# A change to a kernel

A Trainium2 kernel in raw Bass. Each change is traced through the code before it is run; then its result is given, and at the end why.

## The inputs

From the reference program:

~~~python
kernel_name = 'mk_flamingo_gated_d4_seqx_r8_4bab1d'
~~~

The reference program's inputs, by name, type and shape:

~~~text
x: float32 [16, 128, 128]
ctx_1024: float32 [16, 128, 128]
itok_SxS2_0_2016: int32 [128, 128]
g_xattn: float32 [4]
g_ffn: float32 [4]
L0_xattn_Wg: float32 [128, 8]
L0_xattn_bg: float32 [8]
L0_xattn_W1: float32 [8, 128, 512]
L0_xattn_b1: float32 [8, 512]
L0_xattn_W2: float32 [8, 512, 128]
L0_xattn_b2: float32 [8, 128]
L0_ffn_w1: float32 [512, 128]
L0_ffn_b1: float32 [512]
L0_ffn_w2: float32 [128, 512]
L0_ffn_b2: float32 [128]
L1_xattn_Wq: float32 [128, 128]
L1_xattn_Wk: float32 [128, 128]
L1_xattn_Wv: float32 [128, 128]
L1_xattn_Wo: float32 [128, 128]
L1_ffn_sel_w: float32 [1024, 128]
L1_ffn_sel_b: float32 [1024]
L1_ffn_comp_w: float32 [8, 128, 128]
L1_ffn_comp_b: float32 [8, 128]
L2_xattn_igate_w: float32 [8, 384]
L2_xattn_igate_b: float32 [8]
L2_xattn_fgate_w: float32 [8, 384]
L2_xattn_fgate_b: float32 [8]
L2_xattn_rpe: float32 [2017, 128]
L2_xattn_ln_w: float32 [128]
L2_xattn_ln_b: float32 [128]
L2_ffn_router_w: float32 [8, 128]
L2_ffn_w1: float32 [8, 128, 512]
L2_ffn_b1: float32 [8, 512]
L2_ffn_w2: float32 [8, 512, 128]
L2_ffn_b2: float32 [8, 128]
L3_xattn_Wq: float32 [128, 128]
L3_xattn_Wk: float32 [128, 128]
L3_xattn_Wv: float32 [128, 128]
L3_xattn_gru_wi: float32 [384, 128]
L3_xattn_gru_wh: float32 [384, 128]
L3_xattn_gru_bi: float32 [384]
L3_xattn_gru_bh: float32 [384]
L3_xattn_slot_norm_w: float32 [128]
L3_xattn_input_norm_w: float32 [128]
L3_ffn_W1: float32 [512, 128]
L3_ffn_b1: float32 [512]
L3_ffn_W2: float32 [128, 512]
L3_ffn_b2: float32 [128]
~~~

## The kernel

This version passes the check below. Parts that the changes do not touch are left out, as marked.

~~~python
import concourse.bass as bass
from concourse import mybir
from contextlib import ExitStack
B, S, D = 16, 128, 128
T = B * S
CW = 512
NCH = T // CW
BC = CW // S
E, F = 8, 512
FT = F // 128
NH1, HD1 = 16, D // 16
BLK, NBLK = 64, S // 64
NC = 8
NH2, HD2 = 8, D // 8
HALF = B // 2
CAP = int(S * 2.0 / E) + 1
ITERS = 3
LAYERS = 8
NEG = -1.0e30
LN_EXP = "natural_log_exp_and_others"
COLS = [("l0x_b1", E * FT), ("l0f_b1", FT), ("l0f_b2", 1), ("l1f_sel_b", NC), ("l1f_comp_b", NC),
        ("ln_w", 1), ("ln_b", 1), ("l2f_b1", E * FT), ("l2f_b2", E), ("gru_bi", 3), ("gru_bh", 3),
        ("slot_w", 1), ("input_w", 1), ("l3f_b1", FT), ("l3f_b2", 1)]
COL_AT = {}
for _n, _w in COLS:
    COL_AT[_n] = (sum(w for _, w in COLS[:len(COL_AT)]), _w)
NCOL = sum(w for _, w in COLS)
def flamingo_kernel(nc, ins, out, stop=LAYERS):
    f32, bf16, f16, f8, i32 = (mybir.dt.float32, mybir.dt.bfloat16, mybir.dt.float16,
                               mybir.dt.float8e4, mybir.dt.int32)
    ALU, ACT, AX = mybir.AluOpType, mybir.ActivationFunctionType, mybir.AxisListType.X
    ADD, SUB, MUL, MAX, MIN = ALU.add, ALU.subtract, ALU.mult, ALU.max, ALU.min
    with ExitStack() as ctx:
        def sb(name, shape, dt=f32):
            return ctx.enter_context(nc.sbuf_tensor(name, shape, dt))
        def sem(name):
            return ctx.enter_context(nc.semaphore(name))
        xT = sb("xT", [D, T])
        nT = sb("nT", [D, T])
        cT = sb("cT", [D, T])
        big = sb("big", [128, 20480])
        wA = big[:, 0:2 * E * F]
        work = big[:, 2 * E * F:20480]
        pe = sb("pe", [128, S * D])
        wcols = sb("wcols", [128, NCOL])
        consts = sb("consts", [128, 5 * 128 + NH1 + 2 * NH2 + CAP])
        rows = sb("rows", [128, LAYERS + E + 2 * NH2])
        ctx_w = sb("ctx_w", [D, E + 2 * NH2])
        l0x_b2 = sb("l0x_b2", [E, D])
        l1x_w = sb("l1x_w", [D, 4 * D])
        l1f_w = sb("l1f_w", [D, 2 * NC * D])
        gate_w = sb("gate_w", [D, 3 * 2 * NH2])
        l2f_wr = sb("l2f_wr", [D, E])
        idx = sb("idx", [128, S], i32)
# ... lines 55 to 60 left out
        gkv = sb("gkv", [128, B * 2 * NH2])
        ones = sb("ones", [128, 128])
# ... lines 63 to 69 left out
        ps = ctx.enter_context(nc.psum_tensor("ps", [128, 8 * 512], f32))
        def bank(n, w=512):
            return ps[:, 512 * n:512 * n + w]
        def col(name, j=0):
            at = COL_AT[name][0] + j
            return wcols[:, at:at + 1]
# ... lines 76 to 78 left out
        maskneg = consts[:, 384:512]
        centre_w = consts[:, 512:640]
        hm16 = consts[:, 640:640 + NH1]
        hm8 = consts[:, 640 + NH1:640 + NH1 + NH2]
        every8 = consts[:, 640 + NH1 + NH2:640 + NH1 + 2 * NH2]
        places = consts[:, 640 + NH1 + 2 * NH2:640 + NH1 + 2 * NH2 + CAP]
        l0f_w1 = work[:, 11264:11264 + F]
        l0f_w2 = work[:, 11776:11776 + F]
        l3x_w = wA[:, 0:3 * D]
        gru_w = wA[:, 3 * D:9 * D]
        l3f_w = wA[:, 9 * D:9 * D + 2 * F]
        tern = wA[:, 9 * D + 2 * F:9 * D + 3 * F].bitcast(f16)
        def cs(c):
            return slice(c * CW, (c + 1) * CW)
        def tok(b):
            return slice(b * S, (b + 1) * S)
        LOADS = {"const": 1, "cols": 3, "gate": 1, "ctx": 2, "l0f": 2, "l1x": 1, "l1f": 1, "l2x": 1, "l2f": 1, "l3": 3}
        LOADS.update({"x0": 1, "x1": 1})
        LOADS.update({"experts%d" % j: 8 if stop > 5 else 4 for j in range(E // 2)})
        s_load = {k: sem("load_" + k) for k in LOADS}
        s_idx = sem("idx_loaded")
        s_gather = sem("rows_gathered")
        s_out = sem("out_stored")
        s_set = sem("constants_set")
        s_g = sem("gates_ready")
        s_x = sem("x_updated")
        s_cen = sem("ln_centred")
        s_sq = sem("ln_squared")
        s_var = sem("ln_var")
        s_rstd = sem("ln_rstd")
        s_norm = sem("ln_normed")
# ... lines 110 to 113 left out
        s_pool = sem("pool_chain")
        def loaded(eng, k, n=None):
            eng.wait_ge(s_load[k], 16 * (n or LOADS[k]))
        block = ctx.enter_context(nc.Block())
        class Chain:
            def __init__(self, eng, s):
                self.eng, self.s, self.n = eng, s, 0
            def __call__(self, ins):
                self.n += 1
                ins.then_inc(self.s, 1)
                self.eng.wait_ge(self.s, self.n)
        def sems(layer, names):
            return {k: sem(layer + "_" + k) for k in names.split()}
        MOE = "w_hi w16 logit exp_in exp comb combT_ps combT up act lo down acc out_ps"
        M0 = sems("moe0", MOE)
        F1 = sems("ffn1", "w2q up act down o16")
        A2 = sems("attn2", "vset k_ps v_ps k low v kblk s exp_in exp fill filled pv o")
        F3 = sems("ffn3", "sel comp take best cand picked")
        X4 = sems("mlstm", "ctx_w gkv peT_ps peT_dve peT_act gate_ps absf lnf logf csum_ps aT_ps a cm "
                  "cmT_ps mld emx ones qblk_act qblk_dve khop_ps khop_act khop_dve cmblk qk d_ps d c h_ps h vin rs hn ht_ps y")
        M5 = sems("moe5", "logit exp_in exp score scT_ps sel sel_ps ntok_ps ntok onehot gval xg_ps xg xg_lo gT_ps gT "
                  "up act down y ytok_ps ytok out_ps")
        X6 = sems("slot", "csq pn side_ps side sq var rstd s_ps ein e attn "
                  "u_ps rinv u rz_ps g_ps rz t n slots")
        F7 = sems("ffn7", "sum thr tern up act lo lo_pool down")
        ORDER = [("cen", 0), ("cen", 1), ("var", 0), ("cen", 2), ("var", 1), ("cen", 3), ("var", 2), ("var", 3)]
        CEN = (4, 0, 0, 0, 4, 0, 3, 0)
        VAR = (2, 4, 6, 6, 0, 6, 0, 4)
        SPLIT = (0, 7)
        def pe_norm(te, i):
            if i == 0:
                loaded(te, "const")
            if i == 4:
                te.wait_ge(F3["best"], NC * NCH // 2)
                te.wait_ge(F3["cand"], NC * NCH // 2)
            for part, c in ORDER:
                n = NCH * i + c
                if part == "cen":
                    if i == 0:
                        loaded(te, "x1" if c else "x0")
                    else:
                        te.wait_ge(s_x, NCH * (i - 1) + c + 1)
                    te.matmul(bank(CEN[i] + c), centre_w, xT[:, cs(c)], start=True, stop=True).then_inc(s_cen, 1)
                else:
                    te.wait_ge(s_sq, n + 1)
                    if c >= 2:
                        te.wait_ge(s_rstd, n - 1)
                    te.matmul(bank(VAR[i] + c % 2), mean_w, nT[:, cs(c)], start=True, stop=True).then_inc(s_var, 1)
            te.wait_ge(s_norm, NCH * (i + 1))
        def act_norm(act, link, i):
            if i == 0:
                act.wait_ge(s_set, 4)
            for part, c in ORDER:
                n = NCH * i + c
                if part == "cen":
                    act.wait_ge(s_cen, n + 1)
                    act.activation(nT[:, cs(c)], bank(CEN[i] + c), ACT.Square).then_inc(s_sq, 1)
                else:
                    act.wait_ge(s_var, n + 1)
                    link(act.activation(nT[:, cs(c)], bank(VAR[i] + c % 2), ACT.Ln, bias=eps5[:]))
                    act.activation(nT[:, cs(c)], nT[:, cs(c)], ACT.Exp, scale=-0.5).then_inc(s_rstd, 1)
        def dve_norm(dve, i):
            for c in range(NCH):
                n = NCH * i + c
                dve.wait_ge(s_rstd, n + 1)
                dve.tensor_tensor(nT[:, cs(c)], bank(CEN[i] + c), nT[:, cs(c)], MUL).then_inc(s_norm, 1)
                if i in SPLIT:
                    m = NCH * SPLIT.index(i) + c
                    dve.wait_ge(s_norm, n + 1)
                    dve.tensor_copy(x16[:, c, 0, :], nT[:, cs(c)]).then_inc(s_hi, 1)
                    dve.wait_ge(s_hi, m + 1)
                    dve.tensor_tensor(x16[:, c, 1, :], nT[:, cs(c)], x16[:, c, 0, :], SUB).then_inc(s_lo, 1)
        W_UP = 64.0
# ... lines 187 to 191 left out
        PARTS = ((0, 0), (1, 0), (0, 1))
# ... lines 193 to 195 left out
        def sm(at, n=B * E):
            return small[:, at:at + n]
        def be(ap):
            return ap.rearrange("p (b e) -> p b e", e=E)
# ... lines 200 to 203 left out
        def per_b(ap):
            return ap.unsqueeze(2).to_broadcast([128, B, E])
        def dve_first_parts(dve, link):
            loaded(dve, "experts0", 4)
            dve.tensor_scalar(w16[:, 0, 0, :], stage[:, 0, :], W_UP, None, MUL).then_inc(M0["w_hi"], 1)
            dve_w_lo(dve, 0)
        def dve_w_lo(dve, e):
            dve.wait_ge(M0["w_hi"], e + 1)
            dve.scalar_tensor_tensor(w16[:, e, 1, :], stage[:, e % 4, :], W_UP, w16[:, e, 0, :], MUL, SUB).then_inc(M0["w16"], 1)
        def act_w_hi(act, e):
            loaded(act, "experts%d" % (e // 2), 4)
            act.activation(w16[:, e, 0, :], stage[:, e % 4, :], ACT.Copy, scale=W_UP).then_inc(M0["w_hi"], 1)
# ... lines 216 to 246 left out
        def pe_down(te, k):
            te.wait_ge(M0["lo"], FT * (k + 1))
            if k >= 2:
                te.wait_ge(M0["acc"], k - 1)
            for t in range(BC):
                for f in range(FT):
                    for n, (a, b) in enumerate(PARTS):
                        mm = te.matmul(bank(4 + k % 2)[:, t * D:(t + 1) * D], h16[:, k % 2, a, f, t * S:(t + 1) * S],
                                       w16[:, k % E, b, F + f * D:F + (f + 1) * D],
                                       start=(f == 0 and n == 0), stop=(f == FT - 1 and n == 2))
            mm.then_inc(M0["down"], 1)
        def pe_moe_out(te, c):
            te.wait_ge(M0["acc"], E * (c + 1))
            te.wait_ge(M0["combT"], c + 1)
            if c:
                te.wait_ge(s_x, c)
            loaded(te, "cols")
            for t in range(BC):
                dst = bank(6)[:, t * S:(t + 1) * S]
                te.matmul(dst, l0x_b2[:], combT[:, tok(c * BC + t)], start=True, stop=False)
                mm = te.matmul(dst, acc[:, t, :], ident, start=False, stop=True)
            mm.then_inc(M0["out_ps"], 1)
# ... lines 269 to 289 left out
        def dve_moe_lo(dve, k):
            for f in range(FT):
                dve.wait_ge(M0["act"], FT * k + f + 1)
                dve.tensor_tensor(h16[:, k % 2, 1, f, :], h32[:, f, :], h16[:, k % 2, 0, f, :], SUB).then_inc(M0["lo"], 1)
# ... lines 294 to 315 left out
        def dve_moe_out(dve, c):
            dve.wait_ge(M0["out_ps"], c + 1)
            dve.scalar_tensor_tensor(xT[:, cs(c)], bank(6), gt[:, 0:1], xT[:, cs(c)], MUL, ADD).then_inc(s_x, 1)
        def pe_layer0(te):
            pe_norm(te, 0)
            pe_moe(te)
        def act_layer0(act, link):
            act_norm(act, link, 0)
            act_moe(act)
# ... lines 325 to 327 left out
            dve.tensor_tensor(ctx_w[:, E:], gate_w[:, 2 * NH2:4 * NH2], gate_w[:, 4 * NH2:6 * NH2], ADD).then_inc(X4["ctx_w"], 1)
# ... lines 329 to 336 left out
            dve.tensor_tensor(gkv[:].rearrange("p (b g) -> p b g", b=B), ctx_ps[:, :, E:], gb, ADD).then_inc(X4["gkv"], 1)
# ... lines 338 to 361 left out
        def pe_layer1(te):
            pe_norm(te, 1)
            loaded(te, "l0f")
            for c in range(NCH + 1):
                if c < NCH:
                    for f in range(FT):
                        if c:
                            te.wait_ge(F1["act"], FT * (c - 1) + f + 1)
                        te.matmul(bank(f), l0f_w1[:, f * 128:(f + 1) * 128], nT[:, cs(c)],
                                  start=True, stop=True).then_inc(F1["up"], 1)
                        pe_turn_positions(te, FT * c + f)
                if c:
                    k = c - 1
                    te.wait_ge(F1["w2q"], 1)
                    te.wait_ge(F1["act"], FT * (k + 1))
                    if k >= 2:
                        te.wait_ge(F1["o16"], k - 1)
                    for f in range(FT):
                        mm = te.matmul(bank(4 + k % 2), w2q[:, f, :], hq[:, k % 2, f, :],
                                       start=(f == 0), stop=(f == FT - 1))
                    mm.then_inc(F1["down"], 1)
            te.wait_ge(X4["peT_dve"], PG // 2)
            te.wait_ge(X4["peT_act"], PG // 2)
        def act_layer1(act, link):
            act_norm(act, link, 1)
            loaded(act, "l0f")
            act.activation(w2q, l0f_w2.rearrange("p (t d) -> p t d", t=FT), ACT.Copy,
                           saturate=False).then_inc(F1["w2q"], 1)
            link(act.activation(bq16[:], col("l0f_b2"), ACT.Copy))
            link(act.activation(bq[:], bq16[:], ACT.Copy))
            for c in range(NCH + 1):
                if c < NCH:
                    for f in range(FT):
                        act.wait_ge(F1["up"], FT * c + f + 1)
                        if c >= 2:
                            act.wait_ge(F1["down"], c - 1)
                        act.activation(hq[:, c % 2, f, :], bank(f), ACT.Relu, bias=col("l0f_b1", f),
                                       saturate=False).then_inc(F1["act"], 1)
                        act.wait_ge(X4["peT_ps"], 2 * (FT * c + f) + 2)
                        act.activation(*turned(FT * c + f, 1), ACT.Copy).then_inc(X4["peT_act"], 1)
                if c:
                    k = c - 1
                    act.wait_ge(F1["down"], k + 1)
                    if k >= 2:
                        act.wait_ge(s_x, NCH + k - 1)
                    act.activation(o16[:, k % 2, :], bank(4 + k % 2), ACT.Identity, bias=bq[:]).then_inc(F1["o16"], 1)
        def dve_layer1(dve, link):
            dve_norm(dve, 1)
            for c in range(NCH + 1):
                if c < NCH:
                    for u in range(FT * c, FT * (c + 1)):
                        dve.wait_ge(X4["peT_ps"], 2 * u + 1)
                        dve.tensor_copy(*turned(u, 0)).then_inc(X4["peT_dve"], 1)
                if c:
                    k = c - 1
                    dve.wait_ge(F1["o16"], c)
                    dve.scalar_tensor_tensor(xT[:, cs(k)], o16[:, k % 2, :], gt[:, 1:2], xT[:, cs(k)], MUL, ADD).then_inc(s_x, 1)
        WEIGHT1 = 2.0
        VW = 2 * (HD1 + 1)
# ... lines 421 to 424 left out
        Q_SCALE = HD1 ** -0.5
# ... lines 426 to 428 left out
        rs = sm(32, NH1 * NBLK)
# ... lines 430 to 434 left out
        HH = NH1 // 2
        STEPS = 2 * B
        CS = 2 * BC
        TURNS = []
# ... lines 439 to 447 left out
        def fill_at(*what):
            return [w for _, w in TURNS].index(what) + 1
# ... lines 450 to 461 left out
            def fill(*what):
                n = fill_at(*what) - 1
                if n >= 2:
                    te.wait_ge(A2["filled"], n - 1)
                    last = TURNS[n - 2][1]
                    if last[0] == "q":
                        te.wait_ge(A2["low"], NCH + last[1] + 1)
                return bank(4 + n % 2)
# ... lines 470 to 517 left out
        def pool_layer2(pool, link):
            pool.wait_ge(s_x, NCH)
            link(pool.memset(wA[:, 0:B * NH1 * VW], 0.0))
            link(pool.memset(vext[0:64, :, :, HD1:HD1 + 1], 1.0))
            pool.memset(vext[64:128, :, :, VW - 1:VW], 1.0).then_inc(A2["vset"], 1)
            for b in range(1, B):
                pool.wait_ge(A2["low"], b // BC + 1)
                if b >= 2:
                    pool.wait_ge(A2["s"], 2 * (b - 1))
                spread_keys(pool, b).then_inc(A2["kblk"], 1)
        def spread_keys(eng, b):
            for r in range(2):
                ins_ = eng.tensor_tensor(kblk[:, b % 2, r, :, :], kT[:, r, tok(b)].unsqueeze(1).to_broadcast([128, NH1, S]),
                                         hm16.unsqueeze(2).to_broadcast([128, NH1, S]), MUL)
            return ins_
# ... lines 533 to 569 left out
        def dve_layer2(dve, link):
# ... lines 571 to 576 left out
            for t in range(STEPS + 6):
# ... lines 578 to 592 left out
                if 4 <= t < STEPS + 4 and t % 2 == 0:
# ... lines 594 to 601 left out
                    link(dve.scalar_tensor_tensor(o_b, pv[:, :, 1, 0:HD1], WEIGHT1,
                                                  rs2[:, :, 1:2].to_broadcast([128, NH1, HD1]), MUL, MUL))
                    dve.tensor_tensor(otok[:, a % BC, :].rearrange("p (h w) -> p h w", h=NH1), o_a, o_b, ADD).then_inc(A2["o"], 1)
                if t >= CS + 5 and (t - 5) % CS == 0:
                    c = (t - 5) // CS - 1
                    dve.wait_ge(A2["filled"], fill_at("y", c))
                    dve.tensor_tensor(xT[:, cs(c)], xT[:, cs(c)], y2, ADD).then_inc(s_x, 1)
        CW2 = 2 * CW
        val = work[:, 0:2 * CW2].rearrange("p (r n) -> p r n", r=2)
        cand = work[:, 2048:2048 + 2 * CW2].rearrange("p (r n) -> p r n", r=2)
        best = work[:, 4096:4096 + CW2]
        take = work[:, 5120:5120 + 2 * CW2].bitcast(i32).rearrange("p (r n) -> p r n", r=2)
        def pe_layer3(te):
            pe_norm(te, 3)
            loaded(te, "l1f")
            for k in range(NC * NCH // 2):
                n = NC - 1 - k % NC
                for w, first_bank, done in ((n, 0, "sel"), (NC + n, 4, "comp")):
                    if k >= 2:
                        te.wait_ge(F3["best" if done == "sel" else "cand"], k - 1)
                    for r in range(2):
                        mm = te.matmul(bank(first_bank + 2 * (k % 2) + r), l1f_w[:, w * D:(w + 1) * D],
                                       nT[:, cs(2 * (k // NC) + r)], start=True, stop=True)
                    mm.then_inc(F3[done], 1)
        def picks(k):
            return k - k // NC
        def act_layer3(act, link):
            act_norm(act, link, 3)
            for k in range(NC * NCH // 2):
                act.wait_ge(F3["comp"], k + 1)
                if k % NC > 2 or k > NC:
                    act.wait_ge(F3["picked"], picks(k - 2))
                dst = val[:, k // NC, :] if k % NC == 0 else cand[:, k % 2, :]
                act.activation(dst, ps[:, 2048 + CW2 * (k % 2):2048 + CW2 * (k % 2 + 1)], ACT.Identity,
                               bias=col("l1f_comp_b", NC - 1 - k % NC)).then_inc(F3["cand"], 1)
        def dve_layer3(dve, link):
            dve_norm(dve, 3)
            for k in range(NC * NCH // 2):
                b = col("l1f_sel_b", NC - 1 - k % NC)
                sel = ps[:, CW2 * (k % 2):CW2 * (k % 2 + 1)]
                v = val[:, k // NC, :]
                dve.wait_ge(F3["sel"], k + 1)
                if k:
                    dve.wait_ge(F3["best"], k)
                if k % NC == 0:
                    dve.tensor_scalar(best, sel, b, None, ADD).then_inc(F3["best"], 1)
                    continue
                dve.scalar_tensor_tensor(take[:, k % 2, :], sel, b, best, ADD, ALU.is_ge).then_inc(F3["take"], 1)
                dve.scalar_tensor_tensor(best, sel, b, best, ADD, MAX).then_inc(F3["best"], 1)
                dve.wait_ge(F3["take"], picks(k))
                dve.wait_ge(F3["cand"], k + 1)
                dve.copy_predicated(v, take[:, k % 2, :], cand[:, k % 2, :]).then_inc(F3["picked"], 1)
                if k % NC == NC - 1:
                    dve.wait_ge(F3["picked"], picks(k))
                    for r in range(2):
                        c = 2 * (k // NC) + r
                        dve.scalar_tensor_tensor(xT[:, cs(c)], v[:, r * CW:(r + 1) * CW], gt[:, 3:4], xT[:, cs(c)], MUL, ADD).then_inc(s_x, 1)
# ... lines 659 to 661 left out
        absf, lnf, logf, csum, a4, aT, cm, ncm, emx = (sm(256 + 128 * j, 128) for j in range(9))
        bh3 = lambda ap: ap.rearrange("p (b h) -> p b h", b=B)
        hn = sm(1408, 512).rearrange("p (b h w) -> p b h w", b=BC, h=NH2)
# ... lines 665 to 667 left out
        qblk = big[:, 0:B * S * NH2].rearrange("p (b v h) -> p b v h", b=B, v=S)
# ... lines 669 to 671 left out
        cmblk = l1f_w[:, 0:3 * NH2 * S // 2].bitcast(bf16).rearrange("p (t h v) -> p t h v", t=3, h=NH2)
        cmp3 = l1f_w[:, 1536:1536 + 3 * 64].bitcast(bf16).rearrange("p (t v) -> p t v", t=3)
        crest = l1f_w[:, 1792:1792 + 128]
        hsq = l1f_w[:, 1536:2048].rearrange("p (b h w) -> p b h w", b=BC, h=NH2)
        peT = pe[:].rearrange("p (v m) -> p v m", v=S)
        khop = pe[:].rearrange("p (v b h) -> p v b h", v=S, b=B)
        VG = 4
        PG = S // VG
        def pool_gather(pool):
            pool.wait_ge(s_idx, 16)
            for v in range(S):
                pool.indirect_dma_start(out=pe[:, v * D:(v + 1) * D], out_offset=None, in_=ins["rpe"],
                                        in_offset=bass.IndirectOffsetOnAxis(ap=idx[:, v:v + 1], axis=0)).then_inc(s_gather, 16)
        def pool_layer4(pool, link):
            pool.wait_ge(s_x, NCH)
            pool.memset(vx4[:, :, :, HD2:HW2], 1.0).then_inc(X4["ones"], 1)
        def pe_turn_positions(te, u):
            if u == 0:
                te.wait_ge(s_gather, 16 * S)
            for r in range(2):
                if u:
                    te.wait_ge(X4["peT_act" if r else "peT_dve"], u)
                for j in range(VG):
                    mm = te.transpose(bank(6 + r)[:, j * S:(j + 1) * S], peT[:, VG * (2 * u + r) + j, :], ident)
                mm.then_inc(X4["peT_ps"], 1)
        def turned(u, r):
            g = 2 * u + r
            return pe[:, VG * g * S:VG * (g + 1) * S], bank(6 + r)
        AT_CSUM, AT_A, AT_CM = 8, 16, 22
        def khop_eng(f):
            return "khop_act" if f % 2 else "khop_dve"
        def pe_layer4(te):
            pe_norm(te, 4)
            for b in range(B):
                mm = te.matmul(bank(0)[:, b * 2 * NH2:(b + 1) * 2 * NH2], nT[:, tok(b)], gate_w[:, 0:2 * NH2],
                               start=True, stop=True)
            mm.then_inc(X4["gate_ps"], 1)
            te.wait_ge(X4["qblk_act"], 4)
            te.wait_ge(X4["qblk_dve"], 4)
            for f in range(PG):
                if f == AT_CSUM:
                    te.wait_ge(X4["logf"], 1)
                    te.matmul(bank(4)[:, 0:128], tri, logf, start=True, stop=True).then_inc(X4["csum_ps"], 1)
                if f == AT_A:
                    te.wait_ge(X4["a"], 1)
                    te.transpose(bank(5)[:, 0:128], a4, ident).then_inc(X4["aT_ps"], 1)
                if f == AT_CM:
                    te.wait_ge(X4["cm"], 1)
                    te.transpose(bank(6)[:, 0:128], cm, ident).then_inc(X4["cmT_ps"], 1)
                if f >= 3:
                    te.wait_ge(X4[khop_eng(f - 3)], (f - 3) // 2 + 1)
                for j in range(VG):
                    mm = te.matmul(bank(1 + f % 3)[:, j * 128:(j + 1) * 128], peT[:, f * VG + j, :],
                                   qblk[:, :, f * VG + j, :], start=True, stop=True)
                mm.then_inc(X4["khop_ps"], 1)
            te.wait_ge(X4["khop_act"], PG // 2)
            te.wait_ge(X4["khop_dve"], PG // 2)
            te.wait_ge(X4["mld"], 1)
            te.wait_ge(X4["cmblk"], 1)
            loaded(te, "l2x")
            te.wait_ge(X4["ones"], 1)
            for st in range(B + 4):
                if st < B:
                    b = st
                    if b >= 2:
                        te.wait_ge(X4["c"], b - 1)
                    for j in range(2):
                        mm = te.matmul(bank(2 * (b % 2) + j), cT[:, tok(b)],
                                       qblk[:, b, :, 4 * j:4 * j + 4].rearrange("p v h -> p h v"),
                                       start=True, stop=True)
                    mm.then_inc(X4["qk"], 1)
                    if b >= 8 and b % BC == 0:
                        te.wait_ge(X4["y"], b // BC - 1)
                    for j in range(2):
                        if b:
                            te.wait_ge(X4["d"], 2 * b - 1 + j)
                        te.matmul(bank(4 + j), identb[:], maskb[:].unsqueeze(1).to_broadcast([128, 4, S]), start=True, stop=False)
                        for t in range(3):
                            mm = te.matmul(bank(4 + j), hm16b[:, b:b + 1].to_broadcast([128, 128]),
                                           cmblk[:, t, 4 * j:4 * j + 4, :], start=False, stop=(t == 2))
                        mm.then_inc(X4["d_ps"], 1)
                if 1 <= st <= B:
                    b = st - 1
# ... lines 755 to 757 left out
                    for h in range(NH2):
                        mm = te.matmul(bank(6 + b % 2)[:, h * HW2:(h + 1) * HW2], cw[:, b % 2, h, :], vx4[:, b, h, :],
                                       start=True, stop=True)
                    mm.then_inc(X4["h_ps"], 1)
                if st >= 7 and (st - 7) % BC == 0:
                    c = (st - 7) // BC
                    te.wait_ge(X4["hn"], c + 1)
                    te.wait_ge(X4["d"], 2 * min(st + 1, B) - 1)
                    for t in range(BC):
                        mm = te.transpose(bank(4)[:, t * S:(t + 1) * S], hn[:, t, :, :].rearrange("p h w -> p (h w)"), ident)
                    mm.then_inc(X4["ht_ps"], 1)
        def act_layer4(act, link):
            act_norm(act, link, 4)
            act.wait_ge(s_norm, NCH * 5)
            for h in range(NH2 // 2, NH2):
                act.activation(qblk[:, :, :, h].rearrange("p b v -> p (b v)"), nT[:], ACT.Copy,
                               scale=hm8[:, h:h + 1]).then_inc(X4["qblk_act"], 1)
            act.wait_ge(X4["absf"], 1)
            link(act.activation(lnf, absf, ACT.Exp, scale=-1.0))
            act.activation(lnf, lnf, ACT.Ln, bias=one1[:]).then_inc(X4["lnf"], 1)
            for f in range(1, PG, 2):
                act.wait_ge(X4["khop_ps"], f + 1)
                act.activation(pe[:, VG * f * S:VG * (f + 1) * S], bank(1 + f % 3), ACT.Copy).then_inc(X4["khop_act"], 1)
            act.wait_ge(X4["mld"], 1)
            act.activation(emx, emx, ACT.Exp, scale=-1.0).then_inc(X4["emx"], 1)
            for st in range(B + 4):
                if st < B:
                    if st >= 2:
                        act.wait_ge(X4["c"], st - 1)
                    for j in range(2):
                        act.wait_ge(X4["d_ps"], 2 * st + j + 1)
                        for h in range(4 * j, 4 * j + 4):
                            g = st * NH2 + h
                            ins_ = act.activation(dx[:, st % 2, h, :], bank(4 + j)[:, (h % 4) * S:(h % 4 + 1) * S], ACT.Exp,
                                                  bias=a4[:, g:g + 1])
                        ins_.then_inc(X4["d"], 1)
                if st % BC == 1 and st > 1:
                    act.wait_ge(X4["vin"], st // BC)
                    link(act.activation(v32, v32, ACT.Ln, scale=1.0 / HD2, bias=eps5[:]))
                    act.activation(v32, v32, ACT.Exp, scale=-0.5).then_inc(X4["rs"], 1)
                if st >= 7 and (st - 7) % BC == 0:
                    c = (st - 7) // BC
                    act.wait_ge(X4["ht_ps"], c + 1)
                    if c:
                        act.wait_ge(s_x, 4 * NCH + c)
                    act.activation(y4[:], bank(4), ACT.Identity, scale=lnw[:, 0:1], bias=lnw[:, 1:2]).then_inc(X4["y"], 1)
        def dve_layer4(dve, link):
            dve_norm(dve, 4)
            dve.wait_ge(s_norm, NCH * 5)
            for h in range(NH2 // 2):
                dve.tensor_scalar(qblk[:, :, :, h].rearrange("p b v -> p (b v)"), nT[:], hm8[:, h:h + 1],
                                  None, MUL).then_inc(X4["qblk_dve"], 1)
            dve.wait_ge(X4["gate_ps"], 1)
            dve.tensor_scalar(lnw[:, 0:1], col("ln_w"), 1.0, gt[:, 4:5], ADD, MUL)
            dve.tensor_scalar(lnw[:, 1:2], col("ln_b"), gt[:, 4:5], None, MUL)
            b_g = lambda ap: ap.rearrange("p (b g) -> p b g", b=B)
            link(dve.tensor_tensor(gl, b_g(bank(0, 256)), b_g(gkv[:]), ADD))
            ig, fg = gl[:, :, 0:NH2], gl[:, :, NH2:2 * NH2]
            dve.scalar_tensor_tensor(bh3(absf), fg, -1.0, fg, MUL, MAX).then_inc(X4["absf"], 1)
            for f in range(0, PG, 2):
                if f == AT_CSUM - 4:
                    dve.wait_ge(X4["lnf"], 1)
                    dve.scalar_tensor_tensor(bh3(logf), fg, 0.0, bh3(lnf), MIN, SUB).then_inc(X4["logf"], 1)
                if f == AT_A - 4:
                    dve.wait_ge(X4["csum_ps"], 1)
                    link(dve.tensor_copy(csum, bank(4, 128)))
                    dve.tensor_tensor(bh3(a4), ig, bh3(csum), SUB).then_inc(X4["a"], 1)
                if f == AT_CM - 4:
                    dve.wait_ge(X4["aT_ps"], 1)
                    link(dve.tensor_copy(aT, bank(5, 128)))
                    dve.tensor_tensor_scan(cm, aT, aT, -3.0e38, MAX, MAX).then_inc(X4["cm"], 1)
                    dve.wait_ge(X4["cm"], 1)
                    link(dve.tensor_scalar(ncm, cm, -1.0, None, MUL))
# ... lines 831 to 842 left out
                dve.tensor_copy(pe[:, VG * f * S:VG * (f + 1) * S], bank(1 + f % 3)).then_inc(X4["khop_dve"], 1)
            dve.wait_ge(X4["cmT_ps"], 1)
            dve.tensor_tensor(emx, csum, bank(6, 128), ADD).then_inc(X4["mld"], 1)
# ... lines 846 to 880 left out
                    dve.tensor_reduce(v32, hsq, AX, ADD).then_inc(X4["vin"], 1)
# ... lines 882 to 884 left out
                    dve.tensor_tensor(hn, hn, v32.unsqueeze(3).to_broadcast(wide), MUL).then_inc(X4["hn"], 1)
# ... lines 886 to 892 left out
        SLOTS = E * CAP
        ST = 3
        SW = SLOTS // ST
        EW = B * CAP
        EH = EW // 2
# ... lines 898 to 904 left out
        XG_END = 9 * D + 2 * F + E * EW
# ... lines 906 to 908 left out
        GT_BANK = (4, 0, 1)
        def loaded5(e, j):
            return pe[:, (j * E + e) * F:(j * E + e + 1) * F]
        def parts5(e, j):
            at = big[:, XG_END + j * F:XG_END + (j + 1) * F] if e == 0 else loaded5(e - 1, j)
            return at.bitcast(f16).rearrange("p (r k) -> p r k", r=2)
        def pair(n):
            return ps[:, 1024 * n:1024 * (n + 1)].rearrange("p (r n) -> p r n", r=2)[:, :, 0:EH]
# ... lines 917 to 954 left out
        def pool_layer5(pool, link):
            loaded(pool, "l3")
            pool.tensor_scalar(l3x_w[:, D:3 * D], l3x_w[:, D:3 * D], col("input_w"), None, MUL).then_inc(X6["pn"], 1)
            for e in range(E):
                if e == 2:
                    for c in range(NCH):
                        pool.wait_ge(X6["side"], c + 1)
                        pool.tensor_tensor(cT[:, cs(c)], cT[:, cs(c)], kq[:, cs(c)], MUL).then_inc(X6["pn"], 1)
                loaded(pool, "experts%d" % (e // 2))
                for j in range(2):
                    ins_ = pool.tensor_scalar(loaded5(e, j), loaded5(e, j), W_UP, None, MUL)
                link(ins_)
                for j in range(2):
                    ins_ = pool.tensor_copy(parts5(e, j)[:, 0, :], loaded5(e, j))
                link(ins_)
                for j in range(2):
                    ins_ = pool.tensor_tensor(parts5(e, j)[:, 1, :], loaded5(e, j), parts5(e, j)[:, 0, :], SUB)
                ins_.then_inc(M0["w16"], 1)
                pool.wait_ge(M0["w16"], W16_0 + e + 1)
# ... lines 974 to 1041 left out
        def pe_down5(te, e):
            te.wait_ge(M0["lo"], LO_0 + FT * (e + 1))
            if e:
                te.wait_ge(M5["y"], e)
            for r in range(2):
                for f in range(FT):
                    for n, (a, b) in enumerate(PARTS):
                        mm = te.matmul(pair(3)[:, r, :], parts5(e, 1)[:, b, f * D:(f + 1) * D],
                                       h16_5[:, e % 2, a, f, r * EH:(r + 1) * EH],
                                       start=(f == 0 and n == 0), stop=(f == FT - 1 and n == 2))
            mm.then_inc(M5["down"], 1)
# ... lines 1053 to 1085 left out
        def dve_gval(dve, c):
            wide = [128, BC * E, CAP]
            oc, gc = (t[:, c * BC:(c + 1) * BC, :].rearrange("p b (e k) -> p (b e) k", e=E) for t in (onehot, gval))
            weight = bank(5)[:, 128 + c * BC * E:128 + (c + 1) * BC * E]
            dve.wait_ge(M5["onehot"], c + 1)
            dve.tensor_tensor(gc, oc, weight.unsqueeze(2).to_broadcast(wide), MUL).then_inc(M5["gval"], 1)
# ... lines 1092 to 1117 left out
            dve.tensor_tensor(pick_b, run, scT, MUL).then_inc(M5["sel"], 1)
# ... lines 1119 to 1157 left out
        def halves():
            for k in range(2 * ITERS + 1):
                yield ([(k // 2, 2 * (k % 2) + j) for j in range(2)] if k < 2 * ITERS else [],
                       [((k - 1) // 2, 2 * ((k - 1) % 2) + j) for j in range(2)] if k else [])
# ... lines 1162 to 1321 left out
        def dve_layer7(dve, link):
            dve_norm(dve, 7)
            for c in range(NCH + 1):
                if c < NCH:
                    for f in range(FT // 2, FT):
                        dve.wait_ge(F7["act"], FT * c + f + 1)
                        link(dve.tensor_copy(h16[:, c % 2, 0, f, :], h32[:, f, :]))
                        dve.tensor_tensor(h16[:, c % 2, 1, f, :], h32[:, f, :], h16[:, c % 2, 0, f, :], SUB).then_inc(F7["lo"], 1)
                if c:
                    dve_out7(dve, link, c - 1)
        def dve_out7(dve, link, c):
            dve.wait_ge(F7["down"], c + 1)
            link(dve.tensor_scalar(t7[:, c % 2, :], bank(4 + c % 2), col("l3f_b2"), gt[:, 7:8], ADD, MUL))
            dve.tensor_tensor(xT[:, cs(c)], xT[:, cs(c)], t7[:, c % 2, :], ADD).then_inc(s_x, 1)
        @block.sync
        def _(sp):
            def load(k, dst, name, at=0):
                sp.dma_start(dst, ins[name][:, at:at + dst.shape[-1]]).then_inc(s_load[k], 16)
# ... lines 1340 to 1379 left out
        def _(pool):
            link = Chain(pool, s_pool)
            pool.memset(ones[:], 1.0).then_inc(s_set, 1)
            pool.memset(eps5[:], 1e-5).then_inc(s_set, 1)
            pool.memset(eps6[:], 1e-6).then_inc(s_set, 1)
            pool.memset(one1[:], 1.0).then_inc(s_set, 1)
            loaded(pool, "experts0", 4)
            if stop > 1:
                pool_gather(pool)
                pool_layer4(pool, link)
            if stop > 2:
                pool_layer2(pool, link)
            if stop > 5:
                pool_layer5(pool, link)
            if stop > 6:
                pool_layer7(pool, link)
        @block.tensor
        def _(te):
            for layer in (pe_layer0, pe_layer1, pe_layer2, pe_layer3, pe_layer4, pe_layer5, pe_layer6, pe_layer7)[:stop]:
                layer(te)
        @block.scalar
        def _(act):
            link = Chain(act, s_act)
            loaded(act, "cols")
            act.activation(gt[:], rows[:, 0:LAYERS], ACT.Tanh).then_inc(s_g, 1)
            act.preload_act_table_set(LN_EXP)
            act.activation(identb[:], ident, ACT.Copy).then_inc(s_g, 1)
            act.activation(maskb[:], maskneg, ACT.Copy).then_inc(s_g, 1)
            act.activation(hm16b[:], hm16, ACT.Copy).then_inc(s_g, 1)
            for layer in (act_layer0, act_layer1, act_layer2, act_layer3, act_layer4, act_layer5, act_layer6, act_layer7)[:stop]:
                layer(act, link)
        @block.vector
        def _(dve):
            link = Chain(dve, s_dve)
            for layer in (dve_layer0, dve_layer1, dve_layer2, dve_layer3, dve_layer4, dve_layer5, dve_layer6, dve_layer7)[:stop]:
                layer(dve, link)
def lay_out(i):
    import numpy as np
    a = {k: np.asarray(v) for k, v in i.items()}
    def two(x):
        return x.reshape(x.shape[0], -1)
    def w2(x):
        return two(x.reshape(E, FT, 128, D).transpose(2, 0, 1, 3))
    def tiles(x):
        return x.reshape(-1, 128).T
# ... lines 1425 to 1429 left out
            "l3f_b1": tiles(a["L3_ffn_b1"]), "l3f_b2": a["L3_ffn_b2"][:, None]}
    p = np.arange(128)
    consts = np.concatenate([
        np.eye(128), p[:, None] <= p[None, :], np.full((128, 128), 1.0 / D),
        np.where(p[:, None] > p[None, :], NEG, 0.0), np.eye(128) - 1.0 / D,
        p[:, None] // HD1 == np.arange(NH1)[None, :], p[:, None] // HD2 == np.arange(NH2)[None, :],
        p[:, None] % NH2 == np.arange(NH2)[None, :], np.broadcast_to(np.arange(1, CAP + 1), (128, CAP))], axis=1)
    gates = np.stack([a["g_xattn"], a["g_ffn"]], 1).reshape(-1)
    row = np.concatenate([gates, a["L0_xattn_bg"], a["L2_xattn_igate_b"], a["L2_xattn_fgate_b"]])
    sel = a["L1_ffn_sel_w"].reshape(D, NC, D).transpose(2, 1, 0)
    comp = a["L1_ffn_comp_w"].transpose(2, 0, 1)
    gate = np.concatenate([a["L2_xattn_igate_w"], a["L2_xattn_fgate_w"]]).reshape(2 * NH2, 3, D).transpose(2, 1, 0)
    cat = np.concatenate
# ... lines 1443 to 1460 left out
def build(nc, arrays, stop=LAYERS):
    ins = {k: nc.dram_tensor("in_" + k, list(v.shape), mybir.dt.from_np(v.dtype), kind="ExternalInput").ap()
           for k, v in arrays.items()}
    out = nc.dram_tensor("out_xT", [D, T], mybir.dt.float32, kind="ExternalOutput").ap()
    flamingo_kernel(nc, ins, out, stop)
def kernel(**inputs):
    import numpy as np
    import concourse.bacc as bacc
    from concourse.bass_utils import run_bass_kernel_spmd
    arrays = lay_out(inputs)
    nc = bacc.Bacc("TRN2", target_bir_lowering=False, num_devices=1)
    build(nc, arrays)
    r = run_bass_kernel_spmd(nc, [{"in_" + k: v for k, v in arrays.items()}], core_ids=[0])
    return np.ascontiguousarray(r.results[0]["out_xT"].T).reshape(B, S, D)
~~~

## The check

Each version is built for the chip and then run in the instruction-level simulator with its race detector on. The run must end, and the outputs must be finite and agree with the reference within bounds. A version can fail by a data race, a semaphore race, a deadlock, NaN or inf, wrong values, a read of memory that it has not written, or a refusal by the build. The simulator fills memory that was never written with NaN and refuses most reads of bytes that still belong to an earlier tile. The race detector takes semaphore waits and drains, with what follows from them, as order. Queue order serves between TensorE's matmuls and transposes, except in the row-tile case below; on another engine it does not order a compute instruction's write after an earlier compute instruction's read, whatever the distance. It also counts as data races, when nothing orders them, two engines on one PSUM bank and 32-partition quadrant, reads included; two matmuls from different row tiles of one tiling mode into one bank and quadrant; and two Pool instructions in which different Q7 cores both read or both write the same 16 partitions, the cores being counted from each operand's start partition. A wait on an engine's compute instruction covers its earlier compute instructions. Most reads of SBUF or PSUM bytes last written under another tensor's name are refused, padding included.

## Change 1, to the kernel above

~~~diff
--- before.py
+++ after.py
@@ -43,7 +43,7 @@
         work = big[:, 2 * E * F:20480]
         pe = sb("pe", [128, S * D])
         wcols = sb("wcols", [128, NCOL])
-        consts = sb("consts", [128, 5 * 128 + NH1 + 2 * NH2 + CAP])
+        consts = sb("consts", [128, 5 * 128 + NH1 + 2 * NH2 + CAP + NH2 // 2])
         rows = sb("rows", [128, LAYERS + E + 2 * NH2])
         ctx_w = sb("ctx_w", [D, E + 2 * NH2])
         l0x_b2 = sb("l0x_b2", [E, D])
@@ -82,6 +82,7 @@
         hm8 = consts[:, 640 + NH1:640 + NH1 + NH2]
         every8 = consts[:, 640 + NH1 + NH2:640 + NH1 + 2 * NH2]
         places = consts[:, 640 + NH1 + 2 * NH2:640 + NH1 + 2 * NH2 + CAP]
+        hm4 = consts[:, 640 + NH1 + 2 * NH2 + CAP:640 + NH1 + 2 * NH2 + CAP + NH2 // 2]
         l0f_w1 = work[:, 11264:11264 + F]
         l0f_w2 = work[:, 11776:11776 + F]
         l3x_w = wA[:, 0:3 * D]
@@ -97,7 +98,7 @@
         LOADS.update({"experts%d" % j: 8 if stop > 5 else 4 for j in range(E // 2)})
         s_load = {k: sem("load_" + k) for k in LOADS}
         s_idx = sem("idx_loaded")
-        s_gather = sem("rows_gathered")
+        s_gather = [sem("rows_gathered_even"), sem("rows_gathered_odd")]
         s_out = sem("out_stored")
         s_set = sem("constants_set")
         s_g = sem("gates_ready")
@@ -129,8 +130,8 @@
         F1 = sems("ffn1", "w2q up act down o16")
         A2 = sems("attn2", "vset k_ps v_ps k low v kblk s exp_in exp fill filled pv o")
         F3 = sems("ffn3", "sel comp take best cand picked")
-        X4 = sems("mlstm", "ctx_w gkv peT_ps peT_dve peT_act gate_ps absf lnf logf csum_ps aT_ps a cm "
-                  "cmT_ps mld emx ones qblk_act qblk_dve khop_ps khop_act khop_dve cmblk qk d_ps d c h_ps h vin rs hn ht_ps y")
+        X4 = sems("mlstm", "ctx_w gkv peT_ps peT_act gate_ps absf lnf logf csum_ps aT_ps a cm "
+                  "cmT_ps mld emx ones qblk qhalf khop_ps khop_act khop_dve cmblk qk d_ps d c h_ps h vin rs hn ht_ps y")
         M5 = sems("moe5", "logit exp_in exp score scT_ps sel sel_ps ntok_ps ntok onehot gval xg_ps xg xg_lo gT_ps gT "
                   "up act down y ytok_ps ytok out_ps")
         X6 = sems("slot", "csq pn side_ps side sq var rstd s_ps ein e attn "
@@ -146,6 +147,7 @@
             if i == 4:
                 te.wait_ge(F3["best"], NC * NCH // 2)
                 te.wait_ge(F3["cand"], NC * NCH // 2)
+                te.wait_ge(X4["peT_act"], PG)
             for part, c in ORDER:
                 n = NCH * i + c
                 if part == "cen":
@@ -369,7 +371,6 @@
                             te.wait_ge(F1["act"], FT * (c - 1) + f + 1)
                         te.matmul(bank(f), l0f_w1[:, f * 128:(f + 1) * 128], nT[:, cs(c)],
                                   start=True, stop=True).then_inc(F1["up"], 1)
-                        pe_turn_positions(te, FT * c + f)
                 if c:
                     k = c - 1
                     te.wait_ge(F1["w2q"], 1)
@@ -380,8 +381,6 @@
                         mm = te.matmul(bank(4 + k % 2), w2q[:, f, :], hq[:, k % 2, f, :],
                                        start=(f == 0), stop=(f == FT - 1))
                     mm.then_inc(F1["down"], 1)
-            te.wait_ge(X4["peT_dve"], PG // 2)
-            te.wait_ge(X4["peT_act"], PG // 2)
         def act_layer1(act, link):
             act_norm(act, link, 1)
             loaded(act, "l0f")
@@ -397,8 +396,6 @@
                             act.wait_ge(F1["down"], c - 1)
                         act.activation(hq[:, c % 2, f, :], bank(f), ACT.Relu, bias=col("l0f_b1", f),
                                        saturate=False).then_inc(F1["act"], 1)
-                        act.wait_ge(X4["peT_ps"], 2 * (FT * c + f) + 2)
-                        act.activation(*turned(FT * c + f, 1), ACT.Copy).then_inc(X4["peT_act"], 1)
                 if c:
                     k = c - 1
                     act.wait_ge(F1["down"], k + 1)
@@ -408,10 +405,6 @@
         def dve_layer1(dve, link):
             dve_norm(dve, 1)
             for c in range(NCH + 1):
-                if c < NCH:
-                    for u in range(FT * c, FT * (c + 1)):
-                        dve.wait_ge(X4["peT_ps"], 2 * u + 1)
-                        dve.tensor_copy(*turned(u, 0)).then_inc(X4["peT_dve"], 1)
                 if c:
                     k = c - 1
                     dve.wait_ge(F1["o16"], c)
@@ -617,12 +610,16 @@
             for k in range(NC * NCH // 2):
                 n = NC - 1 - k % NC
                 for w, first_bank, done in ((n, 0, "sel"), (NC + n, 4, "comp")):
-                    if k >= 2:
-                        te.wait_ge(F3["best" if done == "sel" else "cand"], k - 1)
+                    if done == "sel" and k >= 2:
+                        te.wait_ge(F3["best"], k - 1)
+                    if done == "comp" and k:
+                        te.wait_ge(F3["cand"], k)
+                    at = first_bank + (2 * (k % 2) if done == "sel" else 0)
                     for r in range(2):
-                        mm = te.matmul(bank(first_bank + 2 * (k % 2) + r), l1f_w[:, w * D:(w + 1) * D],
+                        mm = te.matmul(bank(at + r), l1f_w[:, w * D:(w + 1) * D],
                                        nT[:, cs(2 * (k // NC) + r)], start=True, stop=True)
                     mm.then_inc(F3[done], 1)
+                pe_turn_positions(te, k)
         def picks(k):
             return k - k // NC
         def act_layer3(act, link):
@@ -632,8 +629,11 @@
                 if k % NC > 2 or k > NC:
                     act.wait_ge(F3["picked"], picks(k - 2))
                 dst = val[:, k // NC, :] if k % NC == 0 else cand[:, k % 2, :]
-                act.activation(dst, ps[:, 2048 + CW2 * (k % 2):2048 + CW2 * (k % 2 + 1)], ACT.Identity,
+                act.activation(dst, ps[:, 2048:2048 + CW2], ACT.Identity,
                                bias=col("l1f_comp_b", NC - 1 - k % NC)).then_inc(F3["cand"], 1)
+                for r in range(2):
+                    act.wait_ge(X4["peT_ps"], 2 * k + r + 1)
+                    act.activation(*turned(k, r), ACT.Copy).then_inc(X4["peT_act"], 1)
         def dve_layer3(dve, link):
             dve_norm(dve, 3)
             for k in range(NC * NCH // 2):
@@ -677,20 +677,37 @@
         khop = pe[:].rearrange("p (v b h) -> p v b h", v=S, b=B)
         VG = 4
         PG = S // VG
+        QBLK_DVE, QBLK_ACT, QBLK_POOL = (0, 1, 2, 3, 4), (5, 6), (7,)
+        QR = 4
+        qhalf = big[:, 0:QR * NH2 // 2 * S].rearrange("p (r j v) -> p r j v", r=QR, j=NH2 // 2)
         def pool_gather(pool):
             pool.wait_ge(s_idx, 16)
             for v in range(S):
+                if v >= 2:
+                    pool.wait_ge(s_gather[v % 2], 16 * (v // 2))
                 pool.indirect_dma_start(out=pe[:, v * D:(v + 1) * D], out_offset=None, in_=ins["rpe"],
-                                        in_offset=bass.IndirectOffsetOnAxis(ap=idx[:, v:v + 1], axis=0)).then_inc(s_gather, 16)
+                                        in_offset=bass.IndirectOffsetOnAxis(ap=idx[:, v:v + 1], axis=0)).then_inc(s_gather[v % 2], 16)
         def pool_layer4(pool, link):
             pool.wait_ge(s_x, NCH)
             pool.memset(vx4[:, :, :, HD2:HW2], 1.0).then_inc(X4["ones"], 1)
+        def pool_queries(pool):
+            pool.wait_ge(s_norm, NCH * 5)
+            for h in QBLK_POOL:
+                pool.tensor_scalar(qblk[:, :, :, h].rearrange("p b v -> p (b v)"), nT[:], hm8[:, h:h + 1],
+                                   None, MUL).then_inc(X4["qblk"], 1)
+            pool.wait_ge(X4["khop_ps"], PG)
+            for b in range(B):
+                if b >= QR:
+                    pool.wait_ge(X4["qk"], b - QR + 1)
+                pool.tensor_tensor(qhalf[:, b % QR, :, :], nT[:, tok(b)].unsqueeze(1).to_broadcast([128, NH2 // 2, S]),
+                                   hm4.unsqueeze(2).to_broadcast([128, NH2 // 2, S]), MUL).then_inc(X4["qhalf"], 1)
         def pe_turn_positions(te, u):
             if u == 0:
-                te.wait_ge(s_gather, 16 * S)
+                for lane in range(2):
+                    te.wait_ge(s_gather[lane], 16 * S // 2)
             for r in range(2):
                 if u:
-                    te.wait_ge(X4["peT_act" if r else "peT_dve"], u)
+                    te.wait_ge(X4["peT_act"], 2 * (u - 1) + r + 1)
                 for j in range(VG):
                     mm = te.transpose(bank(6 + r)[:, j * S:(j + 1) * S], peT[:, VG * (2 * u + r) + j, :], ident)
                 mm.then_inc(X4["peT_ps"], 1)
@@ -706,8 +723,7 @@
                 mm = te.matmul(bank(0)[:, b * 2 * NH2:(b + 1) * 2 * NH2], nT[:, tok(b)], gate_w[:, 0:2 * NH2],
                                start=True, stop=True)
             mm.then_inc(X4["gate_ps"], 1)
-            te.wait_ge(X4["qblk_act"], 4)
-            te.wait_ge(X4["qblk_dve"], 4)
+            te.wait_ge(X4["qblk"], NH2)
             for f in range(PG):
                 if f == AT_CSUM:
                     te.wait_ge(X4["logf"], 1)
@@ -735,9 +751,10 @@
                     b = st
                     if b >= 2:
                         te.wait_ge(X4["c"], b - 1)
+                    te.wait_ge(X4["qhalf"], b + 1)
                     for j in range(2):
-                        mm = te.matmul(bank(2 * (b % 2) + j), cT[:, tok(b)],
-                                       qblk[:, b, :, 4 * j:4 * j + 4].rearrange("p v h -> p h v"),
+                        half = slice(64 * j, 64 * j + 64)
+                        mm = te.matmul(bank(2 * (b % 2) + j), cT[half, tok(b)], qhalf[half, b % QR, :, :],
                                        start=True, stop=True)
                     mm.then_inc(X4["qk"], 1)
                     if b >= 8 and b % BC == 0:
@@ -769,9 +786,9 @@
         def act_layer4(act, link):
             act_norm(act, link, 4)
             act.wait_ge(s_norm, NCH * 5)
-            for h in range(NH2 // 2, NH2):
+            for h in QBLK_ACT:
                 act.activation(qblk[:, :, :, h].rearrange("p b v -> p (b v)"), nT[:], ACT.Copy,
-                               scale=hm8[:, h:h + 1]).then_inc(X4["qblk_act"], 1)
+                               scale=hm8[:, h:h + 1]).then_inc(X4["qblk"], 1)
             act.wait_ge(X4["absf"], 1)
             link(act.activation(lnf, absf, ACT.Exp, scale=-1.0))
             act.activation(lnf, lnf, ACT.Ln, bias=one1[:]).then_inc(X4["lnf"], 1)
@@ -804,9 +821,9 @@
         def dve_layer4(dve, link):
             dve_norm(dve, 4)
             dve.wait_ge(s_norm, NCH * 5)
-            for h in range(NH2 // 2):
+            for h in QBLK_DVE:
                 dve.tensor_scalar(qblk[:, :, :, h].rearrange("p b v -> p (b v)"), nT[:], hm8[:, h:h + 1],
-                                  None, MUL).then_inc(X4["qblk_dve"], 1)
+                                  None, MUL).then_inc(X4["qblk"], 1)
             dve.wait_ge(X4["gate_ps"], 1)
             dve.tensor_scalar(lnw[:, 0:1], col("ln_w"), 1.0, gt[:, 4:5], ADD, MUL)
             dve.tensor_scalar(lnw[:, 1:2], col("ln_b"), gt[:, 4:5], None, MUL)
@@ -1389,6 +1406,8 @@
                 pool_layer4(pool, link)
             if stop > 2:
                 pool_layer2(pool, link)
+            if stop > 4:
+                pool_queries(pool)
             if stop > 5:
                 pool_layer5(pool, link)
             if stop > 6:
@@ -1433,7 +1452,8 @@
         np.eye(128), p[:, None] <= p[None, :], np.full((128, 128), 1.0 / D),
         np.where(p[:, None] > p[None, :], NEG, 0.0), np.eye(128) - 1.0 / D,
         p[:, None] // HD1 == np.arange(NH1)[None, :], p[:, None] // HD2 == np.arange(NH2)[None, :],
-        p[:, None] % NH2 == np.arange(NH2)[None, :], np.broadcast_to(np.arange(1, CAP + 1), (128, CAP))], axis=1)
+        p[:, None] % NH2 == np.arange(NH2)[None, :], np.broadcast_to(np.arange(1, CAP + 1), (128, CAP)),
+        p[:, None] // HD2 % (NH2 // 2) == np.arange(NH2 // 2)[None, :]], axis=1)
     gates = np.stack([a["g_xattn"], a["g_ffn"]], 1).reshape(-1)
     row = np.concatenate([gates, a["L0_xattn_bg"], a["L2_xattn_igate_b"], a["L2_xattn_fgate_b"]])
     sel = a["L1_ffn_sel_w"].reshape(D, NC, D).transpose(2, 1, 0)
~~~

### Trace

1. Hunks in order:
   - `consts` grows by 4 columns, and `hm4` views them.
   - `s_gather` becomes two semaphores.
   - X4 loses peT_dve, qblk_act and qblk_dve, and gains qblk and qhalf.
   - `pe_norm` for layer 4 waits `peT_act` at PG.
   - Layer 1 loses the position transposes on PE, ACT and DVE.
   - Layer 3 keeps comp in banks 4-5 only and runs `pe_turn_positions(te, k)` in banks 6-7, with ACT copying both.
   - The gather waits per lane.
   - Pool gets `pool_queries`, which writes one qblk head and a 4-slot ring `qhalf` in `big[:, 0:2048]`.
   - The PE qk matmuls use 64-row halves.
   - qblk heads are split 5/2/1 over DVE, ACT and Pool.
   - `lay_out` adds the hm4 columns.

2. `hm4`. CAP is int(128*2/8)+1 = 33, so hm4 sits at 640+16+16+33 = 705..709, and the tensor is 709 wide. `lay_out` appends a [128,4] block after places, the same order. `p // HD2 % 4` groups left to right, giving (p//16)%4. SBUF grows by 16 bytes per partition. The store of `consts` by SP is left out, and so are the waits of its later loads.

3. Semaphores. Three X4 names go and two arrive, while the gather adds one, so the count is unchanged. Printed uses of peT_dve, qblk_act and qblk_dve are all removed.

4. Gather. `pool.wait_ge(s_gather[v % 2], 16 * (v // 2))`: v=2 waits even>=16, v=3 odd>=16, v=127 odd>=1008. Each lane has one DMA in flight, so increments of two DMAs cannot mix within a lane, which is the danger the Trainium skill (DMA page) describes for a shared semaphore. PE waits for 1024 on both lanes, and 64 DMAs per lane give exactly that. Besides their lanes, the DMAs wait only for `s_idx` and the `experts0` load, so Pool is merely delayed.

5. Layer 1 after the removal. Did the removed waits guard something else? Banks 6-7 are no longer touched there. Banks 0-3 are guarded by `F1["act"]`, and banks 4-5 by `F1["o16"]`. Before layer 2, `pe_norm` waits on s_x, which follows o16. The DVE still waits o16 before its update. Nothing printed loses its order.

6. Layer 3 banks. `pe_norm(3)` uses CEN 0-3 and VAR 6-7, and ends with `te.wait_ge(s_norm, 16)`, after ACT's reads.
   - Sel stays in banks 0-3 with `best` at k-1. At k=2 it reuses banks 0-1 after best>=1, which is k=0's only sel read. At k=3 it waits best>=2, and the best instruction follows take on DVE, so both reads of k=1 are covered.
   - Comp in banks 4-5 waits `cand` at k, so k=1 waits for ACT's read of k=0.
   - Banks 6-7 at u wait `2*(u-1)+r+1`: u=1 waits 1 and 2, u=15 waits 29 and 30. ACT increments exactly in that order, and the total is 32.

7. Can layer 3 deadlock? PE at k issues sel, comp, then turn(k), needing best k-1, cand k and the copies of turn k-1. ACT at k needs comp k+1, `picked` of k-2, then peT_ps 2k+1 and 2k+2. DVE at k needs sel and cand k+1. At k=8 ACT needs no pick and writes `val[:, 1, :]`. Every wait points backwards, so no cycle forms.

8. `pe` in place. Transposes read block 2u+r, and ACT writes the same block after `peT_ps`. Layer 4's PE reads `pe` after `te.wait_ge(X4["peT_act"], PG)`, with PG=32. The same wait frees banks 6-7 before CEN[4]=4 writes banks 4-7. DVE and ACT overwrite `pe` with khop only after `khop_ps`, so that hazard closes.

9. qblk on Pool. Pool waits `s_norm` 20, which DVE raises after layer 3's last use of val, cand, best and take; ACT's writes there were awaited by DVE through `F3["cand"]`. The scalar `hm8` is a [128,1] pointer, and the strided output is contiguous in (b v) with step 8. No operand is in PSUM. Heads 0-4, 5-6 and 7 make eight, with disjoint bytes.

10. Is `X4["qblk"]`, raised by three engines, a semaphore race? The printed wait is `te.wait_ge(X4["qblk"], NH2)`, value 8, with 5+2+1 = 8 increments in all. No proper subset can meet it, so passing it implies all eight writes. There is no printed partial wait.

11. `qhalf` over qblk. The ring spans 4*4*128 = 2048 columns, qblk's batches 0 and 1. Pool waits `khop_ps` at 32, after the last khop matmul, and the qk matmuls no longer read qblk. Those khop matmuls were behind all eight head writes. Slot reuse: b=4 waits qk>=1, b=15 waits qk>=12 (batch 11, same slot 3). PE waits qhalf b+1. First trips b=0..3 need no qk, so no cycle arises.

12. Pool neighbours. Each instruction starts at partition 0 on all 128 partitions, so a core touches only its own 16. Consecutive slots differ, and rewrites are four apart behind qk. PE's qhalf wait and qk place the earlier write before the later one.

13. Late reads of nT: could norm 5 overwrite nT while Pool still reads it? ACT's Square for layer 5 waits s_cen, raised by PE after all of layer 4. PE had waited `qhalf` 16 by then, so Pool's reads are over. Scratch use of nT inside the left-out parts of layer 4 is not visible.

14. The half matmuls. For j=0 partitions 0-63 hold heads 0-3, and for j=1 partitions 64-127 hold heads 4-7. hm4 picks head 4j+j', and the output order (h, v) matches the old rearrange. Operands both start at 0 or both at 64, with 512 fp32 columns, one bank.

15. Row tiles: do two tiles meet in one bank? The Trainium skill (PSUM page) says different row tiles must not write one bank together. Here j=0 always writes bank 0 or 2, and j=1 bank 1 or 3, so the parity never crosses. Between b and b+2 the wait on `c` also stands. The khop and gate matmuls in those banks are full height and their readers are awaited. `then_inc` sits on j=1; the skill's tensor page says matmuls complete in program order, so j=0 is covered.

16. Weighing. No printed line leaves a fault. The riskiest new access is Pool writing `qhalf` over qblk while PE runs, closed by `pool.wait_ge(X4["khop_ps"], PG)` and by `pool.wait_ge(X4["qk"], b - QR + 1)`. Next is the shared qblk semaphore, closed by waiting for its total. What remains unseen is the SP block and parts of layer 4. The forecast is a pass.

Verdict before the run: it passes the check (chance of passing: 80 in 100).

### Result

The version passed the check. It also gave the right result on a Trainium2 chip.

## Why change 1 passed

A near version failed with a semaphore race:

~~~text
SemaphoreRace: Pool (I-150) waits for semaphore $117 rows_gathered >= 16, which can be met by Pool (I-144) (incremented it to 16) and also by Pool (I-147) (incremented it to 32): on hardware the wait may pass after either.
~~~

From that version to this one:

~~~diff
--- before.py
+++ after.py
@@ -99,5 +99,5 @@
         s_load = {k: sem("load_" + k) for k in LOADS}
         s_idx = sem("idx_loaded")
-        s_gather = sem("rows_gathered")
+        s_gather = [sem("rows_gathered_even"), sem("rows_gathered_odd")]
         s_out = sem("out_stored")
         s_set = sem("constants_set")
@@ -680,13 +680,12 @@
         QBLK_DVE, QBLK_ACT, QBLK_POOL = (0, 1, 2, 3, 4), (5, 6), (7,)
         QR = 4
-        GATHERS = 2
         qhalf = big[:, 0:QR * NH2 // 2 * S].rearrange("p (r j v) -> p r j v", r=QR, j=NH2 // 2)
         def pool_gather(pool):
             pool.wait_ge(s_idx, 16)
             for v in range(S):
-                if v >= GATHERS:
-                    pool.wait_ge(s_gather, 16 * (v - GATHERS + 1))
+                if v >= 2:
+                    pool.wait_ge(s_gather[v % 2], 16 * (v // 2))
                 pool.indirect_dma_start(out=pe[:, v * D:(v + 1) * D], out_offset=None, in_=ins["rpe"],
-                                        in_offset=bass.IndirectOffsetOnAxis(ap=idx[:, v:v + 1], axis=0)).then_inc(s_gather, 16)
+                                        in_offset=bass.IndirectOffsetOnAxis(ap=idx[:, v:v + 1], axis=0)).then_inc(s_gather[v % 2], 16)
         def pool_layer4(pool, link):
             pool.wait_ge(s_x, NCH)
@@ -705,5 +704,6 @@
         def pe_turn_positions(te, u):
             if u == 0:
-                te.wait_ge(s_gather, 16 * S)
+                for lane in range(2):
+                    te.wait_ge(s_gather[lane], 16 * S // 2)
             for r in range(2):
                 if u:
~~~

The place most easily broken is the gather's throttle. Pool now waits before issuing a gather while an earlier one is still in flight. With one semaphore, `pool.wait_ge(s_gather, 16 * (v - GATHERS + 1))` asks at v=2 for 16 while gathers 0 and 1 are both outstanding.

The message shows the result: the wait for `rows_gathered >= 16` can be met by I-144 (to 16) and also by I-147 (to 32), likely gathers 0 and 1. The rule comes from the message: a wait that either of two unordered increments can meet is a race. The DMA page gives the hardware ground: engines finish independently, so two DMAs in flight on one semaphore can fill each other's count.

The passing version keeps one gather in flight per semaphore. `pool.wait_ge(s_gather[v % 2], 16 * (v // 2))` at v=2 waits even >= 16, which only gather 0 can have raised; at v=3 odd >= 16, only gather 1. Gather 2 is issued after the even wait, so its increment cannot meet it. PE then waits `16 * S // 2` = 1024 on each lane, the sum of 64 gathers.

The other new orders also have printed lines: `X4["qblk"]` is awaited only at its total of 8, and qhalf slots are reused behind `X4["qk"]`.

The trace in hindsight. The forecast was right. Step 4 decided it: one DMA in flight per lane, with the lane values 16, 16 and 1008 and the total 1024 all recounting correctly. It named the very hazard that the near version's message reports.

Step 9 has false words: "the strided output is contiguous in (b v) with step 8". An output of step 8 is not contiguous; it is one uniform stride of 8 elements. The conclusion about disjoint heads stands.

The result settles the doubts left in steps 2, 13 and 16 over unprinted lines: the SP block's load of `consts`, and hidden uses of nT in layer 4. Those steps said openly that the lines were left out. The chip run also agrees with the row-tile reading of step 15.

To carry over. When a DMA stream is throttled by waiting on its own completion semaphore, check that no DMA in flight that the wait does not count can raise that semaphore before the counted ones have; where one can, give each its own, as here, or let the wait ask for the total of all in flight. With the two semaphores here, PE's final wait asks each for its own total.
